# A change to a kernel

A Trainium2 kernel in raw Bass. Each change is traced through the code before it is run; then its result is given, and at the end why.

## The inputs

From the reference program:

~~~python
kernel_name = 'mk_flamingo_gated_d2_seqx_r4_9e6c19'
~~~

The reference program's inputs, by name, type and shape:

~~~text
x: float32 [4, 512, 256]
ctx_2048: float32 [4, 512, 512]
g_xattn: float32 [2]
g_ffn: float32 [2]
L0_xattn_w_qkv: float32 [768, 256]
L0_xattn_w_proj: float32 [256, 256]
L0_xattn_b_proj: float32 [256]
L0_ffn_Win: float32 [256, 64]
L0_ffn_bin_: float32 [64]
L0_ffn_W1: float32 [64, 16]
L0_ffn_b1: float32 [64, 16]
L0_ffn_W2: float32 [64, 16]
L0_ffn_b2: float32 [64]
L0_ffn_Wout: float32 [64, 256]
L0_ffn_bout: float32 [256]
L1_xattn_Wq: float32 [256, 1024]
L1_xattn_Wkv: float32 [512, 2048]
L1_xattn_null_kv: float32 [2, 64]
L1_xattn_Wout: float32 [1024, 256]
L1_xattn_ln_scale: float32 [256]
L1_xattn_ln_bias: float32 [256]
L1_ffn_Wg: float32 [256, 8]
L1_ffn_bg: float32 [8]
L1_ffn_W1: float32 [8, 256, 1024]
L1_ffn_W2: float32 [8, 1024, 256]
L1_ffn_W3: float32 [8, 256, 1024]
~~~

## The kernel

This version passes the check below. Parts that the changes do not touch are left out, as marked.

~~~python
from contextlib import ExitStack
import concourse.bass as bass
from concourse import mybir
F32 = mybir.dt.float32
F32R = mybir.dt.float32r
U32 = mybir.dt.uint32
ALU = mybir.AluOpType
ACT = mybir.ActivationFunctionType
AX_X = mybir.AxisListType.X
P = 128
BANK = 512
LN_EPS = 1e-5
# ... lines 13 to 16 left out
        self.B, self.N, self.D = x.shape
        self.M, self.C = ctx.shape[1], ctx.shape[2]
        self.TT = self.N // P
        self.T = self.B * self.TT
        self.DC = self.D // P
        self.CC = self.C // P
        self.H = 16
        self.DH0 = self.D // self.H
        self.KT0 = (self.M + self.N) // P
# ... lines 26 to 32 left out
class Norm:
    STEPS = 3
    def __init__(self, nc, tiles, stats, mv, work):
        self.nc, self.tiles, self.stats, self.mv, self.work = nc, tiles, stats, mv, work
    def statistics(self, dve, rows, eps):
# ... lines 38 to 44 left out
        var, guess, half, tmp = (self.work[:, i, 0:n] for i in range(4))
# ... lines 46 to 52 left out
        for _ in range(self.STEPS):
# ... lines 54 to 57 left out
            nc.vector.scalar_tensor_tensor(out=guess, in0=tmp, scalar=1.5, in1=guess, op0=ALU.add, op1=ALU.mult)
            dve.drain()
        self.rstd = guess
    def apply(self, out, row, t):
        return self.nc.vector.tensor_scalar(out, row, self.mv[:, t, 0:1], self.work[:, 1, t:t + 1],
                                            ALU.subtract, ALU.mult)
def layer0(nc, s, g, bank, wide, dram):
    T, H, DH, N, D = s.TT, s.H, s.DH0, s.N, s.D
    ST = 64
    K_SCORE, M_ROW = 3 * DH, 3 * DH
# ... lines 68 to 81 stand in the diff
        b_out = sb("b_out", [P, D])
        b_in = sb("b_in", [P, 1])
        w1 = sb("w1", [P, 8])
        b1 = sb("b1", [P, 8])
        w2 = sb("w2", [P, 8])
        b2 = sb("b2", [P, 1])
        ctx_sb = sb("ctx_sb", [P, T, 2 * D])
        xn = sb("xn", [P, T, D])
# ... lines 90 to 102 stand in the diff
        s_in = sb("s_in", [P, N])
        x_bias = sb("x_bias", [P, T, D])
        stats = sb("stats", [P, T, 6])
        mv = sb("mv", [P, T, 2])
        work = sb("work", [P, 4, T])
        norm = Norm(nc, T, stats, mv, work)
        loaded = sem("l0_weights_loaded")
        filled = sem("l0_constants_filled")
        with nc.Block() as block:
# ... lines 112 to 118 stand in the diff
                                 dram["w_in"].rearrange("(c p) n -> p c n", p=P)).then_inc(loaded, 16)
                    rows = slice(half * s.FM, (half + 1) * s.FM)
                    sp.dma_start(w_out[rows, :], dram["w_out"]).then_inc(loaded, 16)
                    sp.dma_start(b_in[rows, :], dram["b_in"].unsqueeze(1)).then_inc(loaded, 16)
                    for dst, src in ((w1, "w1"), (b1, "b1"), (w2, "w2")):
                        sp.dma_start(dst[rows, :], dram[src][:, 8 * half:8 * half + 8]).then_inc(loaded, 16)
                sp.dma_start(b2[0:s.FM, :], dram["b2"].unsqueeze(1)).then_inc(loaded, 16)
                sp.dma_start(b_out[:], dram["b_out"].partition_broadcast(P)).then_inc(loaded, 16)
                sp.wait_ge(loaded, 16 * 17)
            @block.gpsimd
            def _(pool):
# ... lines 130 to 135 stand in the diff
                nc.gpsimd.memset(k_stack[:, :, :, M_ROW:M_ROW + 1], 1.0)
        with nc.Block() as block:
            @block.vector
            def _(dve):
                nc.vector.tensor_scalar(b_proj[:], b_proj[:], g["gates"][:, 0:1], None, ALU.mult)
                nc.vector.tensor_scalar(b_out[:], b_out[:], g["gates"][:, 1:2], None, ALU.mult)
# ... lines 142 to 151 left out
        dup = sem("l0_dup")
        tr_psum = sem("l0_tr_psum")
        tr_act = sem("l0_tr_act")
        tr_dve = sem("l0_tr_dve")
# ... lines 156 to 168 stand in the diff
        xT2_psum = sem("l0_xT2_psum")
        xT2_act = sem("l0_xT2_act")
        xT2_dve = sem("l0_xT2_dve")
        sin_psum = sem("l0_sin_psum")
        sin_ready = sem("l0_sin_ready")
        unit_ready = sem("l0_unit_ready")
# ... lines 175 to 182 stand in the diff
        def key_source(kt):
            return k_stack[:, kt % 2]
        for b in range(s.B):
            x_b = g["x"][:, b * T:(b + 1) * T, :]
            with nc.Block() as block:
                @block.sync
                def _(sp):
                    sp.dma_start(ctx_sb[:], dram["ctx"][b].rearrange("(t p) n -> p t n", p=P)).then_inc(ctx_ready, 16)
                @block.vector
# ... lines 192 to 201 stand in the diff
                        src = src.rearrange("p (h d) -> p h d", h=H)
                        nc.vector.tensor_copy(dst[:, :, 0:DH].bitcast(F32R), src)
                        dve.drain()
                        return nc.vector.tensor_tensor(dst[:, :, DH:2 * DH], src, dst[:, :, 0:DH], ALU.subtract)
                    def split_queries(src, dst):
                        src = src.rearrange("p (h d) -> p h d", h=H)
                        nc.vector.tensor_copy(dst[:, :, 0:DH].bitcast(F32R), src)
                        dve.drain()
                        return nc.vector.tensor_tensor(dst[:, :, 2 * DH:3 * DH], src, dst[:, :, 0:DH], ALU.subtract)
# ... lines 211 to 214 left out
                    for t in range(NCTX):
                        if t >= 2:
                            dve.wait_ge(tr_psum, b * NI + t - 1)
                        split_keys(ctx_sb[:, t, 0:D], key_source(t)).then_inc(split, 1)
                        if t >= 1:
                            evacuate(t - 1)
                    evacuate(NCTX - 1)
                    dve.wait_ge(xT_psum, 2 * b + 2)
                    nc.vector.tensor_copy(xT[:, 1, :], bank(3)).then_inc(xT_dve, 1)
# ... lines 224 to 240 stand in the diff
                        nc.gpsimd.tensor_copy(key_source(t)[:, :, 2 * DH:3 * DH], key_source(t)[:, :, 0:DH]).then_inc(dup, 1)
                        nc.gpsimd.tensor_copy(v_ones[:, t, :, 0:DH],
                                              ctx_sb[:, t, D:2 * D].rearrange("p (h d) -> p h d", h=H))
                    for t in range(T):
                        pool.wait_ge(split, b * (NCTX + T) + NCTX + t + 1)
                        nc.gpsimd.tensor_copy(q_stack[:, t, :, DH:2 * DH], q_stack[:, t, :, 0:DH])
                        ks = key_source(NCTX + t)
                        pool.drain()
                        nc.gpsimd.tensor_copy(ks[:, :, 2 * DH:3 * DH], ks[:, :, 0:DH]).then_inc(dup, 1)
# ... lines 250 to 259 stand in the diff
                        evacuate(t)
                    act.wait_ge(xT_psum, 2 * b + 1)
                    nc.scalar.activation(xT[:, 0, :], bank(2), ACT.Copy).then_inc(xT_act, 1)
                    for t in range(T):
                        act.wait_ge(v_psum, b * T + t + 1)
                        nc.scalar.activation(v_ones[:, NCTX + t, :, 0:DH],
# ... lines 266 to 284 stand in the diff
                        last.then_inc(tr_psum, 1)
                    for t in range(NCTX):
                        pe.wait_ge(dup, b * (NCTX + T) + t + 1)
                        transposes(t)
                    pe.wait_ge(xn_ready, (b + 1) * T)
                    for c in range(s.DC):
                        for t in range(T):
                            last = nc.tensor.transpose(bank(2 + c)[:, t * P:(t + 1) * P],
                                                       xn[:, t, c * P:(c + 1) * P], g["ident"][:])
# ... lines 294 to 296 left out
                    for t in range(T + 1):
                        if t < T:
                            if t >= 2:
                                pe.wait_ge(split, b * (NCTX + T) + NCTX + t - 1)
                                pe.wait_ge(v_copied, b * T + t - 1)
                            for c in range(s.DC):
                                last = nc.tensor.matmul(bank(2 + 2 * (t % 2))[:, 0:2 * D], xT[:, c, t * P:(t + 1) * P],
                                                        w_qkv[:, c, 0:2 * D], start=(c == 0), stop=(c == s.DC - 1))
                            last.then_inc(qk_psum, 1)
                            for c in range(s.DC):
                                last = nc.tensor.matmul(bank(3 + 2 * (t % 2))[:, 0:D], xT[:, c, t * P:(t + 1) * P],
                                                        w_qkv[:, c, 2 * D:3 * D], start=(c == 0), stop=(c == s.DC - 1))
# ... lines 309 to 420 stand in the diff
                def _(pool):
                    for t in range(T):
                        nc.gpsimd.tensor_tensor(x_bias[:, t, :], x_b[:, t, :], b_proj[:], ALU.add).then_inc(bias_added, 1)
                    for t in range(T):
                        pool.wait_ge(resid, b * T + t + 1)
# ... lines 426 to 435 stand in the diff
                        for t in range(T):
                            last = nc.tensor.transpose(bank(4 + c)[:, t * P:(t + 1) * P],
                                                       xn[:, t, c * P:(c + 1) * P], g["ident"][:])
                        last.then_inc(xT2_psum, 1)
                    pe.wait_ge(xT2_act, b + 1)
                    pe.wait_ge(xT2_dve, b + 1)
                    for c in range(s.DC):
                        last = nc.tensor.matmul(bank(6), w_in[:, c, :], xT[:, c, :], start=(c == 0), stop=(c == s.DC - 1))
                    last.then_inc(sin_psum, 1)
                    pe.wait_ge(unit_used, (b + 1) * 8)
                    for t in range(T):
                        nc.tensor.matmul(bank(t)[:, 0:D], gated[:, t * P:(t + 1) * P], w_out[:],
# ... lines 448 to 453 stand in the diff
                    for i in range(8):
                        if i >= 2:
                            act.wait_ge(unit_used, 8 * b + i - 1)
                        nc.scalar.activation(units[:, i % 2, :], s_in[:], ACT.Relu, bias=b1[:, i:i + 1],
# ... lines 458 to 463 stand in the diff
                        nc.vector.scalar_tensor_tensor(out=x_b[:, t, :], in0=bank(t)[:, 0:D], scalar=g["gates"][:, 0:1],
                                                       in1=x_bias[:, t, :], op0=ALU.mult, op1=ALU.add).then_inc(resid, 1)
                    dve.drain()
                    norm.statistics(dve, lambda t: x_b[:, t, :], LN_EPS)
# ... lines 468 to 473 left out
                    for i in range(8):
# ... lines 475 to 478 left out
                        else:
                            dve.drain()
                            nc.vector.scalar_tensor_tensor(out=gated[:], in0=units[:, i % 2, :], scalar=w2[:, i:i + 1],
                                                           in1=gated[:], op0=ALU.mult, op1=ALU.add).then_inc(unit_used, 1)
                    dve.wait_ge(bias_added, 2 * (b + 1) * T)
                    for t in range(T):
                        dve.wait_ge(ffn_psum, b * T + t + 1)
                        nc.vector.scalar_tensor_tensor(out=x_b[:, t, :], in0=bank(t)[:, 0:D], scalar=g["gates"][:, 1:2],
                                                       in1=x_bias[:, t, :], op0=ALU.mult, op1=ALU.add).then_inc(ffn_done, 1)
def layer1(nc, s, g, bank, dram):
    T, H, DH, N, D = s.TT, s.H, s.DH1, s.N, s.D
    PAIRS = H // 2
    KT = s.KT1
    SCALE = float(DH) ** -0.5
    RING = 8
    UNITS = 2 * (KT + 1)
    MAXES = 2 * T + 1
    with ExitStack() as ctx:
        def sb(name, shape, dt=F32):
            return ctx.enter_context(nc.sbuf_tensor("l1_" + name, shape, dt))
        def sem(name):
            return ctx.enter_context(nc.semaphore(name))
# ... lines 501 to 522 left out
        probs = sb("probs", [P, RING, N])
# ... lines 524 to 526 left out
        denom = sb("denom", [P, N])
        oT = sb("oT", [P, PAIRS, N])
# ... lines 529 to 537 left out
        loaded = sem("l1_weights_loaded")
        with nc.Block() as block:
            @block.sync
            def _(sp):
                sp.dma_start(wq[:], dram["wq"].rearrange("(c p) n -> p c n", p=P)).then_inc(loaded, 16)
                sp.dma_start(wk[:], dram["wkv"][:, 0:s.I1].rearrange("(c p) n -> p c n", p=P)).then_inc(loaded, 16)
                sp.dma_start(wv[:], dram["wkv"][:, s.I1:2 * s.I1].rearrange("(c p) n -> p c n", p=P)).then_inc(loaded, 16)
                sp.dma_start(wo[:], dram["wo"].rearrange("(c p) n -> p c n", p=P)).then_inc(loaded, 16)
                sp.dma_start(null_k[:], dram["null_kv"][0].partition_broadcast(P)).then_inc(loaded, 16)
                sp.dma_start(null_col[0:DH, :], dram["null_kv"][0].unsqueeze(1)).then_inc(loaded, 16)
                sp.dma_start(null_col[DH:2 * DH, :], dram["null_kv"][0].unsqueeze(1)).then_inc(loaded, 16)
                sp.dma_start(null_v[:], dram["null_kv"][1:2, :]).then_inc(loaded, 16)
                sp.dma_start(ln_scale[:], dram["ln_scale"].partition_broadcast(P)).then_inc(loaded, 16)
                sp.dma_start(ln_bias[:], dram["ln_bias"].partition_broadcast(P)).then_inc(loaded, 16)
                sp.wait_ge(loaded, 160)
# ... lines 553 to 592 left out
        negmax = sem("l1_negmax")
        negmaxT = sem("l1_negmaxT")
        max_rows = sem("l1_max_rows")
        s_psum = sem("l1_s_psum")
        exp_done = sem("l1_exp_done")
        pv_done = sem("l1_pv_done")
        summed = sem("l1_summed")
        den_psum = sem("l1_den_psum")
        norm_done = sem("l1_norm_done")
# ... lines 602 to 604 left out
        for b in range(s.B):
            x_b = g["x"][:, b * T:(b + 1) * T, :]
            with nc.Block() as block:
                @block.sync
                def _(sp):
                    sp.dma_start(ctxT[:], dram["ctxT"][b].rearrange("(c p) n -> p c n", p=P)).then_inc(ctx_ready, 16)
                @block.tensor
                def _(pe):
                    pe.wait_ge(ctx_ready, 16 * (b + 1))
                    for n in range(2 * KT):
                        kt, half = divmod(n, 2)
                        if n >= 4:
                            pe.wait_ge(v_act if n % 2 else v_dve, b * KT + (n - 4) // 2 + 1)
# ... lines 618 to 636 left out
                def _(act):
                    for n in range(1, 2 * KT, 2):
                        act.wait_ge(v_psum, 2 * KT * b + n + 1)
                        nc.scalar.activation(v_sb[:, n // 2, BANK:2 * BANK], bank(n % 4), ACT.Copy).then_inc(v_act, 1)
                    act.wait_ge(xT_psum, 2 * b + 1)
                    nc.scalar.activation(xT[:, 0, :], bank(4), ACT.Copy).then_inc(xT_act, 1)
                @block.vector
                def _(dve):
# ... lines 645 to 647 left out
                    for n in range(0, 2 * KT, 2):
                        dve.wait_ge(v_psum, 2 * KT * b + n + 1)
                        nc.vector.tensor_copy(v_sb[:, n // 2, 0:BANK], bank(n % 4)).then_inc(v_dve, 1)
# ... lines 651 to 653 left out
                    nc.vector.tensor_copy(s_null[:], bank(6)[:, 0:T * H].rearrange("p (t h) -> p t h", t=T)).then_inc(null_read, 1)
            with nc.Block() as block:
                @block.tensor
                def _(pe):
# ... lines 658 to 685 left out
                    def transpose_max(p):
                        pe.wait_ge(negmax, b * PAIRS + p + 1)
                        out = max_bank(p, MAXES - 1)
                        for t in range(T):
                            last = nc.tensor.transpose(out[:, t * P:(t + 1) * P], max_cols[:, t, :], g["ident"][:])
                        last.then_inc(negmaxT, 1)
                    def scores(p, u):
                        kt, j = divmod(u, 2)
                        n = p * UNITS + u
                        if n >= 2:
                            pe.wait_ge(exp_done, b * PAIRS * UNITS + n - 1)
                        if u == 0:
                            pe.wait_ge(max_rows, b * PAIRS + p + 1)
                        if kt < KT:
                            first, second = k1[:, p % 2, j, kt * P:(kt + 1) * P], k2[0:DH + 1, p % 2, j, kt * P:(kt + 1) * P]
                        else:
                            first, second = null1[:], null2[0:DH + 1, :]
                        nc.tensor.matmul(bank(n % 2), first, q1[:, p % 2, j, :], start=True, stop=False)
                        nc.tensor.matmul(bank(n % 2), second, q2[0:DH + 1, p % 2, j, :],
                                         start=False, stop=True).then_inc(s_psum, 1)
                    def weigh_values(p, kt):
                        pe.wait_ge(exp_done, b * PAIRS * UNITS + p * UNITS + 2 * kt + 2)
                        if kt == 0 and p >= 1:
                            pe.wait_ge(norm_done, b * PAIRS + p)
                        for j in range(2):
                            h = 2 * p + j
                            if kt < KT:
                                lhsT, rhs = v_sb[:, kt, h * DH:(h + 1) * DH], probs[:, (p * 2 * KT + 2 * kt + j) % RING, :]
                            else:
                                lhsT, rhs = null_v[:], null_p[:, j, :]
                            last = nc.tensor.matmul(bank(4)[j * DH:(j + 1) * DH, :], lhsT, rhs, start=(kt == 0),
                                                    stop=(kt == KT), tile_position=(0, j * DH), skip_group_check=True)
                        last.then_inc(pv_done, 1)
# ... lines 719 to 745 left out
                def _(act):
                    def round_high(p):
                        act.wait_ge(qk_psum, b * PAIRS + p + 1)
                        q, k, i = bank(6), bank(7), p % 2
                        for j in range(2):
                            rows = slice(j * DH, (j + 1) * DH)
# ... lines 752 to 756 left out
                    def place_max(p):
                        act.wait_ge(negmaxT, b * PAIRS + p + 1)
                        src = bank(2 + (p * MAXES + MAXES - 1) % 2)
# ... lines 760 to 765 left out
                    for p in range(PAIRS):
                        for u in range(UNITS):
                            kt, j = divmod(u, 2)
                            n = p * UNITS + u
                            act.wait_ge(s_psum, b * PAIRS * UNITS + n + 1)
                            if kt < KT:
                                m = p * 2 * KT + u
                                if m >= RING:
                                    back_p, back_u = divmod(m - RING, 2 * KT)
                                    act.wait_ge(pv_done, b * PAIRS * (KT + 1) + back_p * (KT + 1) + back_u // 2 + 1)
                                    act.wait_ge(summed, b * PAIRS + back_p + 1)
                                nc.scalar.activation(probs[:, m % RING, :], bank(n % 2), ACT.Exp, scale=SCALE).then_inc(exp_done, 1)
                            else:
                                if p >= 1 and j == 0:
                                    act.wait_ge(pv_done, b * PAIRS * (KT + 1) + p * (KT + 1))
                                    act.wait_ge(summed, b * PAIRS + p)
                                nc.scalar.activation(null_p[:, j, :], bank(n % 2)[0:1, :], ACT.Exp, scale=SCALE).then_inc(exp_done, 1)
# ... lines 783 to 803 left out
                def _(dve):
                    def split_low(p):
                        dve.wait_ge(hi_done, b * PAIRS + p + 1)
                        q, k, i = bank(6), bank(7), p % 2
                        for j in range(2):
                            rows, other = slice(j * DH, (j + 1) * DH), slice((1 - j) * DH, (2 - j) * DH)
# ... lines 810 to 823 left out
                    def normalize(p):
                        dve.wait_ge(den_psum, b * PAIRS + p + 1)
                        nc.vector.reciprocal(denom[:], bank(5))
                        dve.drain()
                        nc.vector.tensor_tensor(oT[:, p, :], bank(4), denom[:], ALU.mult).then_inc(norm_done, 1)
# ... lines 829 to 861 left out
def experts(nc, s, g, bank, dram, out):
    T, D, E, N, B = s.T, s.D, s.E, s.N, s.B
    TB = s.TT
    NB = T // TB
    TOP = 2
# ... lines 867 to 873 left out
    with ExitStack() as ctx:
        def sb(name, shape, dt=F32):
            return ctx.enter_context(nc.sbuf_tensor("moe_" + name, shape, dt))
        def sem(name):
            return ctx.enter_context(nc.semaphore(name))
# ... lines 879 to 885 left out
        zeros = sb("zeros", [P, D])
# ... lines 887 to 891 left out
        before = sb("before", [P, E, E])
# ... lines 893 to 908 left out
        rows = sb("rows", [P, TOP * T, D])
# ... lines 910 to 918 left out
        loaded = sem("moe_router_loaded")
# ... lines 920 to 932 left out
        with nc.Block() as block:
            @block.sync
            def _(sp):
# ... lines 936 to 938 left out
                sp.dma_start(xs_dram.rearrange("(n p) d -> p n d", p=P),
                             zeros[:].unsqueeze(1).to_broadcast([P, TILES * HALVES, D])).then_inc(cleared, 16)
            @block.gpsimd
            def _(pool):
                nc.gpsimd.memset(zeros[:], 0.0).then_inc(zeroed, 1)
# ... lines 944 to 956 left out
            def _(dve):
                for b in range(NB):
# ... lines 959 to 962 left out
                    if b >= 1:
                        dve.wait_ge(xT_psum, 2 * b)
                        nc.vector.tensor_copy(xT[:, 1, (b - 1) * N:b * N], bank(2 * ((b - 1) % 2) + 1)).then_inc(xT_dve, 1)
                dve.wait_ge(xT_psum, 2 * NB)
                nc.vector.tensor_copy(xT[:, 1, (NB - 1) * N:NB * N], bank(2 * ((NB - 1) % 2) + 1)).then_inc(xT_dve, 1)
                dve.wait_ge(lg_psum, 1)
                dve.wait_ge(loaded, 32)
# ... lines 970 to 972 left out
            def _(act):
                for b in range(NB):
                    act.wait_ge(xT_psum, 2 * b + 1)
                    nc.scalar.activation(xT[:, 0, b * N:(b + 1) * N], bank(2 * (b % 2)), ACT.Copy).then_inc(xT_act, 1)
            @block.tensor
            def _(pe):
# ... lines 979 to 988 left out
                pe.wait_ge(loaded, 32)
# ... lines 990 to 996 left out
        with nc.Block() as block:
            @block.vector
            def _(dve):
# ... lines 1000 to 1035 left out
                src, d = 0, 1
                while d <= T:
# ... lines 1038 to 1041 left out
                    src, d = 1 - src, 2 * d
# ... lines 1043 to 1050 left out
                src, d = 0, 1
                while d <= E:
# ... lines 1053 to 1056 left out
                    src, d = 1 - src, 2 * d
# ... lines 1058 to 1075 left out
            def _(act):
                act.wait_ge(tops, 1)
                nc.scalar.activation(top[:, 3, :], top[:, 2, :], ACT.Exp).then_inc(exped, 1)
# ... lines 1079 to 1085 left out
            def _(pool):
                pool.wait_ge(cleared, 16)
                pool.wait_ge(scaled, 1)
                for t in range(T):
                    for k in range(TOP):
                        nc.gpsimd.indirect_dma_start(
                            out=xs_dram, out_offset=bass.IndirectOffsetOnAxis(ap=slot_ids[:, k, t:t + 1], axis=0),
                            in_=rows[:, TOP * t + k, :], in_offset=None).then_inc(scattered, 16)
# ... lines 1094 to 1104 left out
        with nc.Block() as block:
# ... lines 1106 to 1119 left out
                def transposes(i):
                    pe.wait_ge(xs_ready[i % 2], 16 * (i // 2 + 1))
                    if i >= 1:
                        pe.wait_ge(xsT_ready, i)
                    for c in range(s.DC):
                        for h in range(HALVES):
                            last = nc.tensor.transpose(bank(7)[:, c * ROWS + h * P:c * ROWS + (h + 1) * P],
                                                       xs[:, i % 2, h, c * P:(c + 1) * P], g["ident"][:])
                    last.then_inc(xsT_psum, 1)
# ... lines 1129 to 1165 left out
            def _(dve):
                def evacuate_xsT(i):
                    dve.wait_ge(xsT_psum, i + 1)
                    nc.vector.tensor_copy(xsT[:, i % 2], bank(7).rearrange("p (c n) -> p c n", c=s.DC)).then_inc(xsT_ready, 1)
# ... lines 1170 to 1177 left out
                for i in range(TILES):
                    for f in range(FT):
                        k = i * FT + f
                        dve.wait_ge(gate_done, k + 1)
                        nc.vector.tensor_tensor(hid[:, k % 3, :], bank(k % 3)[:, ROWS:2 * ROWS], gate[:, k % 3, :],
                                                ALU.mult).then_inc(hid_ready, 1)
# ... lines 1184 to 1205 left out
        with nc.Block() as block:
# ... lines 1207 to 1214 left out
            def _(dve):
                for t in range(T):
# ... lines 1217 to 1219 left out
                    nc.vector.scalar_tensor_tensor(out=g["x"][:, t, :], in0=rows[:, TOP * t, :], scalar=g["gates"][:, 3:4],
                                                   in1=g["x"][:, t, :], op0=ALU.mult, op1=ALU.add).then_inc(fin, 1)
# ... lines 1222 to 1227 left out
def flamingo(nc, dram, out):
    s = Shapes(dram["x"], dram["ctx"], dram["w_in"], dram["w_router"], dram["moe_w1"], dram["null_kv"], dram["wq"])
    with ExitStack() as ctx:
        def sb(name, shape, dt=F32):
            return ctx.enter_context(nc.sbuf_tensor(name, shape, dt))
        psum = ctx.enter_context(nc.psum_tensor("psum", [P, 8 * BANK], F32))
        def bank(i):
            return psum[:, i * BANK:(i + 1) * BANK]
        def wide(i):
            return psum[:, i * BANK:(i + 2) * BANK]
# ... lines 1238 to 1241 left out
        with nc.Block() as block:
            @block.sync
            def _(sp):
                for i in range(2):
                    for j, name in enumerate(("g_xattn", "g_ffn")):
                        sp.dma_start(gates_raw[:, 2 * i + j:2 * i + j + 1],
                                     dram[name][i:i + 1].partition_broadcast(P)).then_inc(gates_loaded, 16)
                for b in range(s.B):
                    sp.dma_start(g["x"][:, b * s.TT:(b + 1) * s.TT, :],
                                 dram["x"][b].rearrange("(t p) n -> p t n", p=P)).then_inc(x_loaded, 16)
# ... lines 1252 to 1262 left out
        layer0(nc, s, g, bank, wide, dram)
        layer1(nc, s, g, bank, dram)
        experts(nc, s, g, bank, dram, out)
def kernel(**inputs):
    import numpy as np
# ... lines 1268 to 1281 stand in the diff
        "ln_scale": a["L1_xattn_ln_scale"], "ln_bias": a["L1_xattn_ln_bias"],
        "w_router": a["L1_ffn_Wg"], "b_router": a["L1_ffn_bg"],
        "moe_w1": a["L1_ffn_W1"], "moe_w2": a["L1_ffn_W2"], "moe_w3": a["L1_ffn_W3"],
    }
    arrays = {f"in_{k}": np.ascontiguousarray(v) for k, v in arrays.items()}
    nc = bacc.Bacc("TRN2", target_bir_lowering=False, num_devices=1)
    dram = {k[3:]: nc.dram_tensor(k, v.shape, mybir.dt.from_np(v.dtype), kind="ExternalInput").ap()
            for k, v in arrays.items()}
    out = nc.dram_tensor("out_x", a["x"].shape, F32, kind="ExternalOutput").ap()
# ... lines 1291 to 1293 left out
~~~

## The check

Each version is built for the chip and then run in the instruction-level simulator with its race detector on. The run must end, and the outputs must be finite and agree with the reference within bounds. A version can fail by a data race, a semaphore race, a deadlock, NaN or inf, wrong values, a read of memory that it has not written, or a refusal by the build. The simulator fills memory that was never written with NaN and refuses most reads of bytes that still belong to an earlier tile.

## Change 1, to the kernel above

~~~diff
--- before.py
+++ after.py
@@ -68,14 +68,14 @@
     PAIRS, QUADS = H // 2, H // 4
     KT = s.KT0
     SCALE = float(DH) ** -0.5
-    PT_RING = 8
+    PT_RING = 6
     with ExitStack() as ctx:
         def sb(name, shape, dt=F32):
             return ctx.enter_context(nc.sbuf_tensor("l0_" + name, shape, dt))
         def sem(name):
             return ctx.enter_context(nc.semaphore(name))
         w_qkv = sb("w_qkv", [P, s.DC, 3 * D])
-        w_proj = sb("w_proj", [P, QUADS, D])
+        w_proj = sb("w_proj", [P, s.DC, D])
         b_proj = sb("b_proj", [P, D])
         w_in = sb("w_in", [P, s.DC, P])
         w_out = sb("w_out", [P, D])
@@ -90,13 +90,14 @@
         xT = sb("xT", [P, s.DC, N])
         q_stack = sb("q_stack", [P, T, H, ST])
         k_stack = sb("k_stack", [P, 2, H, ST])
-        qT = sb("qT", [P, PAIRS, N], F32R)
         kT = sb("kT", [P, PAIRS, KT * P], F32R)
-        qmT = sb("qmT", [P, 2, 2, N], F32R)
+        qT = sb("qT", [P, 2, 4, N], F32R)
         v_ones = sb("v_ones", [P, KT, H, 2 * DH])
-        probs = sb("probs", [P, PT_RING, 2 * P * 4])
-        oT = sb("oT", [P, QUADS, N])
-        denom = sb("denom", [P, N])
+        probs = sb("probs", [P, PT_RING, 2, N])
+        pv = sb("pv", [P, N])
+        o_tok = sb("o_tok", [P, T, H, DH])
+        recip = sb("recip", [P, T, 4])
+        oT = sb("oT", [P, s.DC, N])
         tile_max = sb("tile_max", [P, T, H, 2])
         units = sb("units", [P, 2, N])
         gated = sb("gated", [P, N])
@@ -112,7 +113,7 @@
             @block.sync
             def _(sp):
                 sp.dma_start(w_qkv[:], dram["w_qkvT"].rearrange("(c p) n -> p c n", p=P)).then_inc(loaded, 16)
-                sp.dma_start(w_proj[:], dram["w_projT"].rearrange("(g p) n -> p g n", p=P)).then_inc(loaded, 16)
+                sp.dma_start(w_proj[:], dram["w_projT"].rearrange("(c p) n -> p c n", p=P)).then_inc(loaded, 16)
                 sp.dma_start(b_proj[:], dram["b_proj"].partition_broadcast(P)).then_inc(loaded, 16)
                 for half in range(2):
                     sp.dma_start(w_in[:, :, half * s.FM:(half + 1) * s.FM],
@@ -130,6 +131,7 @@
                 nc.gpsimd.memset(q_stack[:], 0.0)
                 nc.gpsimd.memset(k_stack[:], 0.0)
                 nc.gpsimd.memset(v_ones[:], 1.0)
+                nc.gpsimd.memset(qT[:].bitcast(F32), 0.0)
                 pool.drain()
                 nc.gpsimd.memset(b2[s.FM:P, :], 0.0)
                 pool.drain()
@@ -156,13 +158,18 @@
         max_psum = sem("l0_max_psum")
         max_read = sem("l0_max_read")
         negmax = sem("l0_negmax")
-        qm_psum = sem("l0_qm_psum")
-        qm_ready = sem("l0_qm_ready")
+        q_psum = sem("l0_q_psum")
+        q_ready = sem("l0_q_ready")
         s_psum = sem("l0_s_psum")
         exp_done = sem("l0_exp_done")
         pv_done = sem("l0_pv_done")
-        norm_done = sem("l0_norm_done")
+        pv_copied = sem("l0_pv_copied")
+        o_psum = sem("l0_o_psum")
+        o_ready = sem("l0_o_ready")
         bias_added = sem("l0_bias_added")
+        oT_psum = sem("l0_oT_psum")
+        oT_act = sem("l0_oT_act")
+        oT_dve = sem("l0_oT_dve")
         proj_psum = sem("l0_proj_psum")
         resid = sem("l0_resid")
         xn2_ready = sem("l0_xn2_ready")
@@ -175,8 +182,7 @@
         unit_used = sem("l0_unit_used")
         ffn_psum = sem("l0_ffn_psum")
         ffn_done = sem("l0_ffn_done")
-        items = [("k", t) for t in range(s.KT0 - T)] + [i for t in range(T) for i in (("k", s.KT0 - T + t), ("q", t))]
-        NI = len(items)
+        NI = s.KT0
         NCTX = s.KT0 - T
         def item_banks(i):
             return (6, 7) if i % 2 == 0 else (0, 1)
@@ -192,10 +198,8 @@
                 def _(dve):
                     n_split = b * (NCTX + 2 * T)
                     def evacuate(i):
-                        kind, t = items[i]
                         dve.wait_ge(tr_psum, b * NI + i + 1)
-                        dst = kT if kind == "k" else qT
-                        nc.vector.tensor_copy(dst[:, 4:8, t * P:(t + 1) * P],
+                        nc.vector.tensor_copy(kT[:, 4:8, i * P:(i + 1) * P],
                                               bank(item_banks(i)[1]).rearrange("p (a n) -> p a n", a=4)
                                               ).then_inc(tr_dve, 1)
                     def split_keys(src, dst):
@@ -224,17 +228,16 @@
                     for t in range(T):
                         dve.wait_ge(qk_psum, b * T + t + 1)
                         kt = NCTX + t
-                        dve.wait_ge(tr_psum, b * NI + (NCTX + 2 * t - 3 if t >= 2 else NCTX - 1 + t))
+                        dve.wait_ge(tr_psum, b * NI + kt - 1)
                         qk = bank(2 + 2 * (t % 2))
                         split_queries(qk[:, 0:D], q_stack[:, t])
                         split_keys(qk[:, D:2 * D], key_source(kt)).then_inc(split, 1)
                         if t >= 1:
-                            evacuate(NCTX + 2 * t - 2)
-                            evacuate(NCTX + 2 * t - 1)
-                    evacuate(NI - 2)
+                            evacuate(kt - 1)
                     evacuate(NI - 1)
                 @block.gpsimd
                 def _(pool):
+                    nc.gpsimd.memset(q_stack[:, :, :, M_ROW:M_ROW + 1], 0.0)
                     pool.wait_ge(ctx_ready, 16 * (b + 1))
                     for t in range(NCTX):
                         pool.wait_ge(split, b * (NCTX + T) + t + 1)
@@ -250,10 +253,8 @@
                 @block.scalar
                 def _(act):
                     def evacuate(i):
-                        kind, t = items[i]
                         act.wait_ge(tr_psum, b * NI + i + 1)
-                        dst = kT if kind == "k" else qT
-                        nc.scalar.activation(dst[:, 0:4, t * P:(t + 1) * P],
+                        nc.scalar.activation(kT[:, 0:4, i * P:(i + 1) * P],
                                              bank(item_banks(i)[0]).rearrange("p (a n) -> p a n", a=4),
                                              ACT.Copy).then_inc(tr_act, 1)
                     for t in range(NCTX):
@@ -266,19 +267,15 @@
                                              bank(3 + 2 * (t % 2))[:, 0:D].rearrange("p (h d) -> p h d", h=H),
                                              ACT.Copy).then_inc(v_copied, 1)
                         if t >= 1:
-                            evacuate(NCTX + 2 * t - 2)
-                            evacuate(NCTX + 2 * t - 1)
-                    evacuate(NI - 2)
+                            evacuate(NCTX + t - 1)
                     evacuate(NI - 1)
                 @block.tensor
                 def _(pe):
                     def transposes(i):
-                        kind, t = items[i]
                         if i >= 2:
                             pe.wait_ge(tr_act, b * NI + i - 1)
                             pe.wait_ge(tr_dve, b * NI + i - 1)
-                        src = key_source(t) if kind == "k" else q_stack[:, t]
-                        src = src.rearrange("p h r -> p (h r)")
+                        src = key_source(i).rearrange("p h r -> p (h r)")
                         for p in range(PAIRS):
                             dst = bank(item_banks(i)[p // 4])[:, (p % 4) * P:(p % 4 + 1) * P]
                             last = nc.tensor.transpose(dst, src[:, p * P:(p + 1) * P], g["ident"][:])
@@ -309,112 +306,152 @@
                             last.then_inc(v_psum, 1)
                         if t >= 1:
                             pe.wait_ge(dup, b * (NCTX + T) + NCTX + t)
-                            transposes(NCTX + 2 * t - 2)
-                            transposes(NCTX + 2 * t - 1)
-            UNITS = H * KT // 2
+                            transposes(NCTX + t - 1)
+            UNITS = QUADS * KT * 2
             MAXES = H * T * 2
-            STEPS = KT // 2
+            Q_ITEMS = 2 * PAIRS
             with nc.Block() as block:
                 @block.tensor
                 def _(pe):
+                    q_items = [0]
+                    def stack_queries(quad, with_max):
+                        if with_max:
+                            pe.wait_ge(negmax, b * QUADS + quad + 1)
+                        for c in range(2):
+                            if q_items[0] >= 1:
+                                pe.wait_ge(q_ready, b * Q_ITEMS + q_items[0])
+                            p = 2 * quad + c
+                            for t in range(T):
+                                src = q_stack[:, t].rearrange("p h r -> p (h r)")
+                                last = nc.tensor.transpose(bank(7)[:, t * P:(t + 1) * P],
+                                                           src[:, p * P:(p + 1) * P], g["ident"][:])
+                            last.then_inc(q_psum, 1)
+                            q_items[0] += 1
                     def max_scores(n):
                         h, r = divmod(n, 2 * T)
                         t, half = divmod(r, 2)
                         if n >= 2:
                             pe.wait_ge(max_read, b * MAXES + n - 1)
-                        row = (h % 2) * ST
-                        nc.tensor.matmul(bank(4 + n % 2), qT[row:row + K_SCORE, h // 2, t * P:(t + 1) * P],
-                                         kT[row:row + K_SCORE, h // 2, half * BANK:(half + 1) * BANK],
+                        nc.tensor.matmul(bank(4 + n % 2), qT[:, (h // 4) % 2, h % 4, t * P:(t + 1) * P],
+                                         kT[:, h // 2, half * BANK:(half + 1) * BANK],
                                          start=True, stop=True).then_inc(max_psum, 1)
-                    def stack_with_max(quad):
-                        pe.wait_ge(negmax, b * QUADS + quad + 1)
-                        for pair in range(2):
-                            n = b * PAIRS + 2 * quad + pair
-                            if 2 * quad + pair >= 1:
-                                pe.wait_ge(qm_ready, n)
-                            for t in range(T):
-                                src = q_stack[:, t].rearrange("p h r -> p (h r)")
-                                p = 2 * quad + pair
-                                last = nc.tensor.transpose(bank(7)[:, t * P:(t + 1) * P],
-                                                           src[:, p * P:(p + 1) * P], g["ident"][:])
-                            last.then_inc(qm_psum, 1)
                     def scores(n):
-                        quad, r = divmod(n, 4 * STEPS)
-                        step, j = divmod(r, 4)
+                        quad, r = divmod(n, 2 * KT)
+                        kt, c = divmod(r, 2)
                         if n >= 2:
                             pe.wait_ge(exp_done, b * UNITS + n - 1)
-                        pe.wait_ge(qm_ready, b * PAIRS + 2 * quad + j // 2 + 1)
-                        row = (j % 2) * ST
                         for i in range(2):
-                            kt = 2 * step + i
                             last = nc.tensor.matmul(bank(2 * (n % 2) + i),
-                                                    kT[row:row + M_ROW + 1, 2 * quad + j // 2, kt * P:(kt + 1) * P],
-                                                    qmT[row:row + M_ROW + 1, quad % 2, j // 2, :], start=True, stop=True)
+                                                    kT[:, 2 * quad + c, kt * P:(kt + 1) * P],
+                                                    qT[:, quad % 2, 2 * c + i, :], start=True, stop=True)
                         last.then_inc(s_psum, 1)
-                    def weigh_values(group):
-                        quad, step = divmod(group, STEPS)
-                        pe.wait_ge(exp_done, b * UNITS + 4 * group + 4)
-                        if step == 0 and quad >= 1:
-                            pe.wait_ge(norm_done, b * QUADS + quad)
-                        for i in range(2):
-                            kt = 2 * step + i
-                            for j in range(4):
-                                n = 4 * group + j
-                                last = nc.tensor.matmul(bank(6)[32 * j:32 * j + 32, :], v_ones[:, kt, 4 * quad + j, :],
-                                                        probs[:, n % PT_RING, i * BANK:(i + 1) * BANK],
-                                                        start=(kt == 0), stop=(kt == KT - 1), tile_position=(0, 32 * j),
-                                                        skip_group_check=True)
+                    def weigh_values(quad, kt):
+                        n = 2 * (quad * KT + kt)
+                        pe.wait_ge(exp_done, b * UNITS + n + 2)
+                        if kt == 0 and quad >= 1:
+                            pe.wait_ge(pv_copied, b * QUADS + quad)
+                        for j in range(4):
+                            last = nc.tensor.matmul(bank(6)[32 * j:32 * j + 32, :], v_ones[:, kt, 4 * quad + j, :],
+                                                    probs[:, (n + j // 2) % PT_RING, j % 2, :],
+                                                    start=(kt == 0), stop=(kt == KT - 1), tile_position=(0, 32 * j),
+                                                    skip_group_check=True)
                         last.then_inc(pv_done, 1)
+                    def tokens_first(quad):
+                        pe.wait_ge(pv_copied, b * QUADS + quad + 1)
+                        if quad >= 1:
+                            pe.wait_ge(o_ready, b * QUADS + quad)
+                        pe.wait_ge(q_ready, b * Q_ITEMS + q_items[0])
+                        for t in range(T):
+                            last = nc.tensor.transpose(bank(7)[:, t * P:(t + 1) * P], pv[:, t * P:(t + 1) * P], g["ident"][:])
+                        last.then_inc(o_psum, 1)
+                    stack_queries(0, False)
+                    pe.wait_ge(q_ready, b * Q_ITEMS + 2)
                     for n in range(8 * T):
                         max_scores(n)
-                    stack_with_max(0)
+                        if n == T:
+                            stack_queries(1, False)
+                    stack_queries(0, True)
                     for quad in range(QUADS):
-                        for step in range(STEPS):
-                            for j in range(4):
-                                u = 4 * step + j
-                                scores(4 * STEPS * quad + u)
+                        pe.wait_ge(q_ready, b * Q_ITEMS + q_items[0])
+                        if quad >= 1:
+                            tokens_first(quad - 1)
+                        for kt in range(KT):
+                            for c in range(2):
+                                u = 2 * kt + c
+                                scores(2 * KT * quad + u)
                                 if quad + 1 < QUADS:
                                     max_scores(8 * T * (quad + 1) + 2 * u)
                                     max_scores(8 * T * (quad + 1) + 2 * u + 1)
-                            if step >= 1:
-                                weigh_values(STEPS * quad + step - 1)
-                        weigh_values(STEPS * quad + STEPS - 1)
+                            if kt >= 1:
+                                weigh_values(quad, kt - 1)
+                        if quad + 2 < QUADS:
+                            if quad >= 1:
+                                pe.wait_ge(o_ready, b * QUADS + quad)
+                            stack_queries(quad + 2, False)
+                        weigh_values(quad, KT - 1)
                         if quad + 1 < QUADS:
-                            stack_with_max(quad + 1)
+                            if quad + 2 >= QUADS:
+                                pe.wait_ge(o_ready, b * QUADS + quad)
+                            stack_queries(quad + 1, True)
+                    tokens_first(QUADS - 1)
                 @block.scalar
                 def _(act):
-                    for n in range(UNITS):
-                        act.wait_ge(s_psum, b * UNITS + n + 1)
-                        if n >= PT_RING:
-                            act.wait_ge(pv_done, b * (UNITS // 4) + n // 4 - 1)
-                        nc.scalar.activation(probs[:, n % PT_RING, :], wide(2 * (n % 2)), ACT.Exp,
-                                             scale=SCALE).then_inc(exp_done, 1)
+                    q_items = [0]
+                    def place_queries(quad):
+                        for c in range(2):
+                            act.wait_ge(q_psum, b * Q_ITEMS + q_items[0] + 1)
+                            for i in range(2):
+                                rows = slice(i * ST, (i + 1) * ST)
+                                last = nc.scalar.activation(qT[rows, quad % 2, 2 * c + i, :], bank(7)[rows, :], ACT.Copy)
+                            last.then_inc(q_ready, 1)
+                            q_items[0] += 1
+                    def copy_values(quad):
+                        act.wait_ge(pv_done, b * QUADS * KT + (quad + 1) * KT)
+                        if quad >= 1:
+                            act.wait_ge(o_psum, b * QUADS + quad)
+                        nc.scalar.activation(pv[:], bank(6), ACT.Copy).then_inc(pv_copied, 1)
+                    place_queries(0)
+                    place_queries(1)
+                    place_queries(0)
+                    for quad in range(QUADS):
+                        for u in range(2 * KT):
+                            n = 2 * KT * quad + u
+                            act.wait_ge(s_psum, b * UNITS + n + 1)
+                            if n >= PT_RING:
+                                act.wait_ge(pv_done, b * QUADS * KT + (n - PT_RING) // 2 + 1)
+                            nc.scalar.activation(probs[:, n % PT_RING], wide(2 * (n % 2)), ACT.Exp,
+                                                 scale=SCALE).then_inc(exp_done, 1)
+                        if quad + 2 < QUADS:
+                            place_queries(quad + 2)
+                        copy_values(quad)
+                        if quad + 1 < QUADS:
+                            place_queries(quad + 1)
                 @block.vector
                 def _(dve):
                     def normalize(quad):
-                        dve.wait_ge(pv_done, b * (UNITS // 4) + STEPS * (quad + 1))
-                        nc.vector.stream_shuffle(denom[:], bank(6), [DH + i % DH for i in range(32)])
+                        dve.wait_ge(o_psum, b * QUADS + quad + 1)
+                        o = bank(7).rearrange("p (t j d) -> p t j d", t=T, j=4)
+                        nc.vector.reciprocal(recip[:], o[:, :, :, DH])
                         dve.drain()
-                        nc.vector.reciprocal(denom[:], denom[:])
-                        dve.drain()
-                        nc.vector.tensor_tensor(oT[:, quad, :], bank(6), denom[:], ALU.mult).then_inc(norm_done, 1)
+                        for t in range(T):
+                            last = nc.vector.tensor_tensor(o_tok[:, t, 4 * quad:4 * quad + 4, :], o[:, t, :, 0:DH],
+                                                           recip[:, t, :].unsqueeze(2).to_broadcast([P, 4, DH]), ALU.mult)
+                        last.then_inc(o_ready, 1)
                     for quad in range(QUADS):
                         for n in range(8 * T * quad, 8 * T * (quad + 1)):
                             h, r = divmod(n, 2 * T)
                             t, half = divmod(r, 2)
                             dve.wait_ge(max_psum, b * MAXES + n + 1)
                             nc.vector.reduce_max(tile_max[:, t, h, half:half + 1], bank(4 + n % 2), AX_X).then_inc(max_read, 1)
+                            if quad >= 2 and n == 8 * T * quad:
+                                normalize(quad - 2)
                         dve.drain()
                         for t in range(T):
                             last = nc.vector.tensor_reduce(
                                 out=q_stack[:, t, 4 * quad:4 * quad + 4, M_ROW:M_ROW + 1].bitcast(F32R),
                                 in_=tile_max[:, t, 4 * quad:4 * quad + 4, :], axis=AX_X, op=ALU.max, negate=True)
                         last.then_inc(negmax, 1)
-                        for pair in range(2):
-                            dve.wait_ge(qm_psum, b * PAIRS + 2 * quad + pair + 1)
-                            nc.vector.tensor_copy(qmT[:, quad % 2, pair, :], bank(7)).then_inc(qm_ready, 1)
-                        if quad >= 1:
-                            normalize(quad - 1)
+                    normalize(QUADS - 2)
                     normalize(QUADS - 1)
             with nc.Block() as block:
                 @block.gpsimd
@@ -426,10 +463,18 @@
                         nc.gpsimd.tensor_tensor(x_bias[:, t, :], x_b[:, t, :], b_out[:], ALU.add).then_inc(bias_added, 1)
                 @block.tensor
                 def _(pe):
-                    for t in range(T):
-                        for q in range(QUADS):
-                            last = nc.tensor.matmul(bank(t)[:, 0:D], oT[:, q, t * P:(t + 1) * P], w_proj[:, q, :],
-                                                    start=(q == 0), stop=(q == QUADS - 1))
+                    for c in range(s.DC):
+                        for t in range(T):
+                            src = o_tok[:, t].rearrange("p h d -> p (h d)")
+                            last = nc.tensor.transpose(bank(4 + c)[:, t * P:(t + 1) * P], src[:, c * P:(c + 1) * P],
+                                                       g["ident"][:])
+                        last.then_inc(oT_psum, 1)
+                    pe.wait_ge(oT_act, b + 1)
+                    pe.wait_ge(oT_dve, b + 1)
+                    for t in range(T):
+                        for c in range(s.DC):
+                            last = nc.tensor.matmul(bank(t)[:, 0:D], oT[:, c, t * P:(t + 1) * P], w_proj[:, c, :],
+                                                    start=(c == 0), stop=(c == s.DC - 1))
                         last.then_inc(proj_psum, 1)
                     pe.wait_ge(xn2_ready, (b + 1) * T)
                     for c in range(s.DC):
@@ -448,6 +493,8 @@
                                          start=True, stop=True).then_inc(ffn_psum, 1)
                 @block.scalar
                 def _(act):
+                    act.wait_ge(oT_psum, 2 * b + 1)
+                    nc.scalar.activation(oT[:, 0, :], bank(4), ACT.Copy).then_inc(oT_act, 1)
                     act.wait_ge(xT2_psum, 2 * b + 1)
                     nc.scalar.activation(xT[:, 0, :], bank(4), ACT.Copy).then_inc(xT2_act, 1)
                     act.wait_ge(sin_ready, b + 1)
@@ -458,6 +505,8 @@
                                              scale=w1[:, i:i + 1]).then_inc(unit_ready, 1)
                 @block.vector
                 def _(dve):
+                    dve.wait_ge(oT_psum, 2 * b + 2)
+                    nc.vector.tensor_copy(oT[:, 1, :], bank(5)).then_inc(oT_dve, 1)
                     for t in range(T):
                         dve.wait_ge(proj_psum, b * T + t + 1)
                         dve.wait_ge(bias_added, 2 * b * T + t + 1)
@@ -1268,14 +1317,10 @@
     import concourse.bacc as bacc
     from concourse.bass_utils import run_bass_kernel_spmd
     a = {k: np.asarray(v) for k, v in inputs.items()}
-    heads, dim = 16, a["x"].shape[2]
-    dh = dim // heads
-    projT = np.zeros((heads, 32, dim), a["L0_xattn_w_proj"].dtype)
-    projT[:, 0:dh, :] = a["L0_xattn_w_proj"].T.reshape(heads, dh, dim)
     arrays = {
         "x": a["x"], "ctx": a["ctx_2048"], "ctxT": a["ctx_2048"].transpose(0, 2, 1),
         "g_xattn": a["g_xattn"], "g_ffn": a["g_ffn"],
-        "w_qkvT": a["L0_xattn_w_qkv"].T, "w_projT": projT.reshape(heads * 32, dim), "b_proj": a["L0_xattn_b_proj"],
+        "w_qkvT": a["L0_xattn_w_qkv"].T, "w_projT": a["L0_xattn_w_proj"].T, "b_proj": a["L0_xattn_b_proj"],
         "w_in": a["L0_ffn_Win"], "b_in": a["L0_ffn_bin_"], "w1": a["L0_ffn_W1"], "b1": a["L0_ffn_b1"],
         "w2": a["L0_ffn_W2"], "b2": a["L0_ffn_b2"], "w_out": a["L0_ffn_Wout"], "b_out": a["L0_ffn_bout"],
         "wq": a["L1_xattn_Wq"], "wkv": a["L1_xattn_Wkv"], "null_kv": a["L1_xattn_null_kv"], "wo": a["L1_xattn_Wout"],
~~~

### Trace

1. Hunks in order.
 - Names: PT_RING becomes 6, w_proj becomes [P, DC, D].
 - Buffers: qT [P,2,4,N] replaces the old qT and qmT. probs becomes [P,6,2,N]. pv, o_tok and recip are new, oT shrinks, denom goes.
 - Weight DMA: w_proj view "(c p) n".
 - Pool initialisation: memset of qT through an F32 bitcast.
 - Semaphores: q_psum, q_ready, pv_copied, o_psum, o_ready, oT_psum, oT_act and oT_dve come in; qm_* and norm_done go.
 - Block one: items reduced to NI = KT0, only keys transposed; per-batch memset of the M_ROW column of q_stack.
 - Block two: banks 0-3 scores, 4-5 maxima, 6 values, 7 shared by query stacks and output transposes.
 - Block three: o_tok transposed through banks 4 and 5 into oT.
 - Host: plain w_proj.T.

2. Sizes. `half * BANK` with two halves gives 1024 keys. bank(2+c) holding T blocks of P, and x_bias with D columns, fit N = 512, D = 256: T = 4, DC = 2, H = 16, DH = 16, KT = 8, NCTX = 4, QUADS = 4, PAIRS = 8. SBUF falls: qmT (8 KiB), denom (2), probs (8), oT (4) and w_proj (2) against pv (2), o_tok (4) and recip. Space is no question.

3. Weight load: still 3 + 12 + 2 = 17 DMAs for `sp.wait_ge(loaded, 16 * 17)`. Row c*128+p of w_proj.T is feature h*16+d, the order `o_tok[:, t].rearrange("p h d -> p (h d)")` yields. Consistent.

4. Block one: can k_stack be overwritten too early? `dve.wait_ge(tr_psum, b * NI + kt - 1)`: kt = 4 wants 3 (items 0-2), kt = 7 wants 6 (items 0-5); slot kt%2 was last read by item kt-2. Covered.

5. Block one, cycle? PE at t = 1 issues item 4 after dup 5 and evacuation count 3. DVE at t = 1 splits kt = 5, then `evacuate(kt - 1)` takes item 4. PE item 6 at t = 3 needs tr_dve 5, which that evacuation gives; item 7 at t = 4 needs 6, from DVE t = 2. ACT evacuates 4, 5, 6 and then 7. DVE at t = 3 wants tr_psum 6, item 5 of PE's t = 2. Every wait points backward.

6. Does the M_ROW memset collide? It writes column 48 of each head; DVE writes 0:16 and 32:48, Pool copies 16:32. Bytes are disjoint. The column's next writer is DVE in block two. Pool's later `pool.drain()` and dup come before the PE's last key transposes, so the zero is in place before block two reads it. The previous batch's readers are two blocks back.

7. Whole-K contraction: are all 128 rows written and is the other head masked? k_stack is zeroed and column 48 set to 1.0, so rows 49-63 of each half of kT are zero, not unwritten. qT is zeroed at the start, and `qT[rows, quad % 2, 2 * c + i, :]` always writes half i for index 2c+i, so the opposite half stays zero in both slots. In the unmaxed stack M_ROW is 0, so the ones row adds nothing to a maximum; in the maxed stack it adds -max. The ACT operands start at partition 0 or 64 and keep their partitions.

8. qT slots. The order is quad 0 plain (slot 0), 1 plain (slot 1), 0 maxed (slot 0). The third stack waits negmax 1, so all 32 maxima of quad 0 are finished. At the end of quad 0, stack 2 plain overwrites slot 0: its transposes follow scores(15) on PE, and the Trainium skill (TensorE) says MATMULs complete in program order; ACT also did the exponentials of those scores. Stack 1 maxed waits negmax 2, after the last slot-1 maximum. Quads 1 and 2 repeat this with slots swapped. `pe.wait_ge(q_ready, b * Q_ITEMS + q_items[0])` at each quad's start sees both stacks landed. 4 quads x 2 stacks x 2 items = 16 = Q_ITEMS.

9. Can a plain stack pick up -max? Quad 1 plain is read before max_scores of quad 1, and DVE writes its negmax only after those maxima. Quads 2 and 3 alike. Other quads' heads are different bytes.

10. Bank 7 handovers. tokens_first(0) at quad 1's start waits for all q_ready (12-stack part: every item so far), then DVE reads. The next stack, `stack_queries(3, False)`, waits o_ready 1. At quad 2 no plain stack remains, and `if quad + 2 >= QUADS` waits o_ready 2 before stack 3 maxed. tokens_first(2) needs o_ready 2, tokens_first(3) needs 3. No ACT/DVE overlap on the bank.

11. Does normalize placement close a cycle? normalize(0) runs on DVE after the first maximum of quad 2, which PE issues in iteration 1, after tokens_first(0); PE needs o_ready 1 only at the end of iteration 1. normalize(1) runs with the first maximum of quad 3, issued in iteration 2 after tokens_first(1). normalize(2) and (3) follow negmax 4, which PE has already consumed before tokens_first(2). ACT: exponentials, place(quad+2), copy_values(quad), place(quad+1); PE: stack(quad+2), weigh(quad,7), stack(quad+1). Same order, no cycle.

12. Ring of 6: exponential n waits `(n - PT_RING) // 2 + 1`. n = 6 wants 1: weigh(0,0) is issued after scores 2 and 3 and needs only exponentials 0 and 1. n = 15 wants 5; PE has issued weigh 4 by kt = 5. n = 22 wants 9 = weigh(1,0), issued at kt = 1 of quad 1. n = 63 wants 29, reached by kt = 5 of quad 3. Slot `(n + j // 2) % PT_RING`, half j%2, matches heads 2c+i.

13. pv and bank 6: copy_values waits for 8 groups and for o_psum of the previous quad; weigh with kt = 0 waits pv_copied. Both directions are guarded.

14. normalize layout: the transpose gives column 32j+d, matching "p (t j d)" with d = 32; d = 16 is the sum of the exponentials, weighed against the ones of `v_ones`, non-zero. The drain separates reciprocal from its use. Each DVE instruction has one PSUM tensor input, which the Trainium skill (PSUM) permits.

15. Shapes: exponential out `probs[:, n % PT_RING]` is [P,2,512] against wide's [P,1024]: equal counts and both contiguous, different rank. The Trainium skill does not say that ranks must match; the element order agrees. A builder check on this, or on F32 zeros in an F32R tensor, cannot be read here and remains the residual risk.

16. Block three: PE transposes into banks 4 and 5; ACT reads 4 at oT_psum 2b+1, DVE reads 5 at 2b+2; PE waits both before projecting into banks 0-3. The later xn transposes into 4 and 5 follow those same waits on PE. ACT and DVE take their copies first in their streams, so neither stalls PE.

17. Weighing: no race, cycle or value fault is found. Correction to step 10: at quad 1's start the items so far number 10 (five stacks), which changes nothing. The riskiest new access is bank 7 shared by ACT and DVE, closed by `pe.wait_ge(o_ready, b * QUADS + quad)` before the next stack. The forecast is a pass, with the operand form of step 15 as the doubt.

Verdict before the run: it passes the check (chance of passing: 83 in 100).

### Result

The version passed the check.

## Why change 1 passed

A near version failed with a data race:

~~~text
PsumBankConflict: PSUM bank conflict (core 0): PE WRITE(psum) and the earlier DVE READ(psum) both use PSUM bank 7, partitions 0-31, and nothing orders them: the earlier instruction is DVE instruction #219 and engine PE is only synchronized with DVE instructions through #214.
Prior Instruction I-1718 : DVE TensorTensor out=[dt.float32@l0_o_tok_set+896:[[1024, 128], [1, 64]]] in=[dt.float32@psum_set+3968:[[4096, 128], [32, 4], [1, 16]], dt.float32@l0_recip_set+12:[[16, 128], [1, 4], [0, 16]]] op=AluOpType.mult  update:S[l0_o_ready]++1
[cut]
~~~

From that version to this one:

~~~diff
--- before.py
+++ after.py
@@ -238,4 +238,5 @@
                 @block.gpsimd
                 def _(pool):
+                    nc.gpsimd.memset(q_stack[:, :, :, M_ROW:M_ROW + 1], 0.0)
                     pool.wait_ge(ctx_ready, 16 * (b + 1))
                     for t in range(NCTX):
@@ -358,4 +359,6 @@
                     def tokens_first(quad):
                         pe.wait_ge(pv_copied, b * QUADS + quad + 1)
+                        if quad >= 1:
+                            pe.wait_ge(o_ready, b * QUADS + quad)
                         pe.wait_ge(q_ready, b * Q_ITEMS + q_items[0])
                         for t in range(T):
~~~

The place most easily broken is PSUM bank 7 in the second block. PE writes query stacks and the `tokens_first` transposes there; ACT reads the stacks, and DVE reads the transposes in `normalize`.

The near version lacks `if quad >= 1: pe.wait_ge(o_ready, b * QUADS + quad)` in `tokens_first`. Its message names a DVE TensorTensor that reads `psum_set+3968`, which is 7*512 + 384, and writes `l0_o_tok_set+896`, which is 3*256 + 2*64: the t = 3 multiply of `normalize(2)`, the one that increments `o_ready`. The PE writer is not printed; likely it is `tokens_first(3)`. There the near version waits only on `pv_copied` and `q_ready`, both ACT increments, so PE's last tie to DVE is negmax 4. That fits #214: a reciprocal and four multiplies lead to #219.

`tokens_first(1)` and `tokens_first(2)` already follow the `o_ready` waits 1 and 2 placed before query stacks. Only the last call, with no stack between it and `tokens_first(2)`, needs the added line: it waits for `o_ready` 3 (plus `b * QUADS`).

The deciding rule is the message's, and the Trainium skill (PSUM) agrees: two engines may not access one bank and quadrant at once.

The trace in hindsight. The forecast was right. Step 10 decided it: it follows bank 7 and states "tokens_first(3) needs 3", the wait that the near version lacks. Step 17 names the right bank, but the instance of the `o_ready` wait it cites is the one "before the next stack"; the last transposes have no stack after them and rest on the wait inside `tokens_first`.

Step 10 is false in "12-stack part": five stacks of two items, 10, precede quad 1's `tokens_first(0)`. Step 17 already gives 10.

Step 8's "Quads 1 and 2 repeat this with slots swapped" holds for quad 1 only: quad 2 has no plain stack, and its maxed stack 3 goes to slot 1, as stack 1 maxed did at the end of quad 0. The ordering it argues is not affected. The other counts recompute as written. Step 15's doubts about unequal rank and F32 zeros in an F32R tensor were left to the builder; the pass settles that the build accepts both. Nothing here was run on a chip.

To carry over. When one PSUM bank is handed between a PE writer and readers on two engines, check every PE write for a wait on each reader, the last call after the loop included, where the waits that covered earlier calls no longer stand between.
